# Layer-norm statistics of the graph stage split between ScalarE and VectorE and moved partly into the edge-sort loop, with the far-row semaphore folded into the constants semaphore

A Trainium2 kernel in raw Bass, reviewed for correctness before it was run.

## The reference

~~~python
import numpy as np
import jax
import jax.numpy as jnp
def _softmax(x, axis=-1):
    return jax.nn.softmax(x, axis=axis)
def _gelu(x):
    return jax.nn.gelu(x, approximate=True)
def _silu(x):
    return jax.nn.silu(x)
def _sigmoid(x):
    return jax.nn.sigmoid(x)
def _layernorm(x, axis=-1, eps=1e-05):
    m = jnp.mean(x, axis=axis, keepdims=True)
    v = jnp.var(x, axis=axis, keepdims=True)
    return (x - m) / jnp.sqrt(v + eps)
def _scatter_add(tgt, idx, src, axis=0):
    return tgt.at[idx].add(src)
def _segment_sum(src, seg, n):
    return jax.ops.segment_sum(src, seg, n)
kernel_name = 'mk_gnn_ffn_d1_gnn_r8_130099'
def setup_inputs(seed: int=0):
    np.random.seed(seed)
    _w = jnp.asarray
    def _rec_inputs():
        import jax
        import jax.numpy as jnp
        _gk = jax.random.key(seed)
        x = -0.0006008 + 1.001 * jax.random.normal(jax.random.fold_in(_gk, 1), (6250, 256), jnp.float32)
        _s = jax.random.randint(jax.random.fold_in(_gk, 2), (50000,), 0, 6250, jnp.int32)
        _d = jax.random.randint(jax.random.fold_in(_gk, 3), (50000,), 0, 6250, jnp.int32)
        _loop = jnp.arange(6250, dtype=jnp.int32)
        src = jnp.concatenate([_s, _d, _loop])
        dst = jnp.concatenate([_d, _s, _loop])
        _o = jnp.argsort(dst, stable=True)
        src = src[_o]
        dst = dst[_o]
        return (x, src, dst)
    x, src, dst = _rec_inputs()
    def _L0_gnn_setup():
        import jax, jax.numpy as jnp
        import numpy as np
        N_NODES = 1250
        N_EDGES = 20000
        D = 256
        P = 2.0
        key = jax.random.key(seed)
        k1, k2, k3, k4 = jax.random.split(key, 4)
        X = jax.random.normal(k1, (N_NODES, D), dtype=jnp.float32)
        edge_index = jax.random.randint(k2, (2, N_EDGES), 0, N_NODES, dtype=jnp.int64)
        scale = 1.0 / np.sqrt(D)
        W_root = jax.random.normal(k3, (D, D), dtype=jnp.float32) * scale
        W_neigh = jax.random.normal(k4, (D, D), dtype=jnp.float32) * scale
        b = jnp.zeros((D,), dtype=jnp.float32)
        return {'X': X, 'edge_index': edge_index, 'W_root': W_root, 'W_neigh': W_neigh, 'b': b}
    _L0_gnn_all = _L0_gnn_setup()
    _L0_gnn_in = {k: v for k, v in _L0_gnn_all.items() if k in ('W_root', 'W_neigh', 'b')}
    del _L0_gnn_all
    def _L0_ffn_setup():
        import jax, jax.numpy as jnp
        import numpy as np
        E, D, H, TOP_K = (6, 256, 256, 2)
        ROUTER_H = D // 2
        key = jax.random.key(seed)
        ks = jax.random.split(key, 12)
        s = 1.0 / np.sqrt(D)
        sh = 1.0 / np.sqrt(H)
        sr = 1.0 / np.sqrt(ROUTER_H)
        return {'features': jax.random.normal(ks[0], (8, 512, D), dtype=jnp.float32), 'router_w1': jax.random.uniform(ks[1], (D, ROUTER_H), jnp.float32, -s, s), 'router_b1': jnp.zeros((ROUTER_H,), jnp.float32), 'router_w2': jax.random.uniform(ks[2], (ROUTER_H, E), jnp.float32, -sr, sr), 'router_b2': jnp.zeros((E,), jnp.float32), 'expert_w1': jax.random.uniform(ks[3], (E, D, H), jnp.float32, -s, s), 'expert_b1': jnp.zeros((E, H), jnp.float32), 'expert_w2': jax.random.uniform(ks[4], (E, H, H), jnp.float32, -sh, sh), 'expert_b2': jnp.zeros((E, H), jnp.float32), 'expert_w3': jax.random.uniform(ks[5], (E, H, D), jnp.float32, -sh, sh), 'expert_b3': jnp.zeros((E, D), jnp.float32)}
    _L0_ffn_all = _L0_ffn_setup()
    _L0_ffn_in = {k: v for k, v in _L0_ffn_all.items() if k in ('router_w1', 'router_b1', 'router_w2', 'router_b2', 'expert_w1', 'expert_b1', 'expert_w2', 'expert_b2', 'expert_w3', 'expert_b3')}
    del _L0_ffn_all
    return {'x': x, 'src': src, 'dst': dst, 'L0_gnn_W_root': _L0_gnn_in['W_root'], 'L0_gnn_W_neigh': _L0_gnn_in['W_neigh'], 'L0_gnn_b': _L0_gnn_in['b'], 'L0_ffn_router_w1': _L0_ffn_in['router_w1'], 'L0_ffn_router_b1': _L0_ffn_in['router_b1'], 'L0_ffn_router_w2': _L0_ffn_in['router_w2'], 'L0_ffn_router_b2': _L0_ffn_in['router_b2'], 'L0_ffn_expert_w1': _L0_ffn_in['expert_w1'], 'L0_ffn_expert_b1': _L0_ffn_in['expert_b1'], 'L0_ffn_expert_w2': _L0_ffn_in['expert_w2'], 'L0_ffn_expert_b2': _L0_ffn_in['expert_b2'], 'L0_ffn_expert_w3': _L0_ffn_in['expert_w3'], 'L0_ffn_expert_b3': _L0_ffn_in['expert_b3']}
def reference(x, src, dst, L0_gnn_W_root, L0_gnn_W_neigh, L0_gnn_b, L0_ffn_router_w1, L0_ffn_router_b1, L0_ffn_router_w2, L0_ffn_router_b2, L0_ffn_expert_w1, L0_ffn_expert_b1, L0_ffn_expert_w2, L0_ffn_expert_b2, L0_ffn_expert_w3, L0_ffn_expert_b3):
    import jax
    import jax.numpy as jnp
    def _L0_gnn_ref(X, edge_index, W_root, W_neigh, b):
        import jax, jax.numpy as jnp
        import numpy as np
        N_NODES = 1250
        N_EDGES = 20000
        D = 256
        P = 2.0
        n = X.shape[0]
        row, col = (edge_index[0], edge_index[1])
        ones = jnp.ones((row.shape[0],), dtype=X.dtype)
        deg = jax.ops.segment_sum(ones, row, num_segments=n)
        denom = jnp.maximum(deg, 1.0)[:, None]
        neigh_sum = jax.ops.segment_sum(X[col], row, num_segments=n)
        neigh_mean = neigh_sum / denom
        H = jax.nn.relu(X @ W_root + neigh_mean @ W_neigh + b)
        diffs = jnp.abs(H[row] - H[col]) ** P
        gg = jax.ops.segment_sum(diffs, row, num_segments=n) / denom
        return jnp.tanh(gg)
    def _L0_ffn_ref(features, router_w1, router_b1, router_w2, router_b2, expert_w1, expert_b1, expert_w2, expert_b2, expert_w3, expert_b3):
        import jax, jax.numpy as jnp
        import numpy as np
        E, D, H, TOP_K = (6, 256, 256, 2)
        ROUTER_H = D // 2
        rh = jax.nn.relu(features @ router_w1 + router_b1)
        expert_logits = jax.nn.softmax(rh @ router_w2 + router_b2, axis=-1)
        top_w, top_i = jax.lax.top_k(expert_logits, TOP_K)
        routing_weights = jax.nn.softmax(top_w, axis=-1)
        h1 = jax.nn.relu(jnp.einsum('bsd,edh->bseh', features, expert_w1) + expert_b1)
        h2 = jax.nn.relu(jnp.einsum('bseh,ehf->bsef', h1, expert_w2) + expert_b2)
        expert_out = jnp.einsum('bsef,efo->bseo', h2, expert_w3) + expert_b3
        sel = jnp.take_along_axis(expert_out, top_i[:, :, :, None], axis=2)
        combined = jnp.sum(sel * routing_weights[..., None], axis=2)
        return combined
    edge_index = jnp.stack([src, dst])
    x = x + _L0_gnn_ref(_layernorm(x, axis=-1), edge_index, L0_gnn_W_root, L0_gnn_W_neigh, L0_gnn_b)
    x = x + _L0_ffn_ref(_layernorm(x, axis=-1)[None], L0_ffn_router_w1, L0_ffn_router_b1, L0_ffn_router_w2, L0_ffn_router_b2, L0_ffn_expert_w1, L0_ffn_expert_b1, L0_ffn_expert_w2, L0_ffn_expert_b2, L0_ffn_expert_w3, L0_ffn_expert_b3)[0]
    return x
_drawn_inputs = setup_inputs
def setup_inputs(seed=0):
    import zlib
    import numpy as np
    out = dict(_drawn_inputs(seed))
    spreads = {'L0_gnn_b': (0.0, 0.1),
     'L0_ffn_router_b1': (0.0, 0.1),
     'L0_ffn_router_b2': (0.0, 0.1),
     'L0_ffn_expert_b1': (0.0, 0.767),
     'L0_ffn_expert_b2': (0.0, 0.325),
     'L0_ffn_expert_b3': (0.0, 0.1)}
    factors = {}
    for name, (base, spread) in spreads.items():
        noise = np.random.default_rng([zlib.crc32(name.encode()), seed]).standard_normal(out[name].shape)
        drawn = base * np.exp(spread * noise) if base else spread * noise
        out[name] = jnp.asarray(drawn.astype(out[name].dtype))
    for name, factor in factors.items():
        out[name] = (out[name] * factor).astype(out[name].dtype)
    return out
~~~

## The kernel before

This version passed the check below.

Parts that the change does not touch are left out, as marked.

~~~python
from contextlib import ExitStack
import concourse.bass as bass
from concourse import mybir
F32 = mybir.dt.float32
F16 = mybir.dt.float16
I32 = mybir.dt.int32
I16 = mybir.dt.int16
U32 = mybir.dt.uint32
ALU = mybir.AluOpType
ACT = mybir.ActivationFunctionType
AX_X = mybir.AxisListType.X
P = 128
EPS = 1e-5
SQUARES = 6
HOTS = 6
BANKS = 4
LAG = 3
OFFS = 8
TOP_PAD = 8
GROUP = 4
ALL_ONE = dict(allow_small_or_imprecise_dtypes=True)
class Count:
# ... lines 23 to 27 left out
def gnn_moe_kernel(nc, x, src, dst, w_root, w_neigh, b_gnn, rw1, rb1, rw2, rb2,
                   ew1, eb1, ew2, eb2, ew3, eb3, out):
    N, D = x.shape
    E = src.shape[0]
    NE, _, HID = ew1.shape
    RH = rw1.shape[1]
    KD = D // P
    KH = HID // P
    NB = -(-N // P)
    LAST = N - (NB - 1) * P
    FULL, TAIL = divmod(E, P)
    T = FULL + (TAIL > 0)
    C = 8
    TC = -(-T // C)
    TW = C * TC
    CC, TH, NB2 = 2 * C, TC // 2, 2 * NB
    R8 = 16
    ROW_BITS, LANE_BITS = 4, 7
    assert 1 << ROW_BITS == R8 and 1 << LANE_BITS == P
    RT = P // R8
    GG = -(-((TH * P + 2 * NB * (R8 - 1)) // R8) // P)
    HI = GG * R8
    NT = ((E + NB * (R8 - 1)) // R8 + NB * (RT - 1)) // RT
    NTR = -(-NT // R8) * R8
    SPARE_ROW = NTR * RT
    TJ = -(-NT // P)
    W1 = D + 2
    W2 = 2 * D
    CODE = 256
    HALF = 1024
    SLOTS = 24
    BT = 13
    MR = 14
    BY_POOL = (0, 3)
    FIRST = 12
    DIGIT = 64
    ROWS_T = TC + 4
    BY_ACT = 8
    CH = 7
    NCH = -(-NB // CH)
    HD = 3
    HR, XS = 2, 3
    YB, YG, XR = 4, 6, 4
    SPREAD = 150
    AHEAD = 6
    with ExitStack() as ctx:
        def sb(name, shape, dt=F32):
            return ctx.enter_context(nc.sbuf_tensor(name, shape, dt))
        def sem(name):
            return ctx.enter_context(nc.semaphore(name))
        def flat(a):
            return a.rearrange("p c b -> p (c b)")
        xn_table = nc.dram_tensor("xn_table", [NB * P, D], F32, kind="Internal").ap()
        h_table = nc.dram_tensor("h_table", [NB * P, D], F32, kind="Internal").ap()
        edge_list = nc.dram_tensor("edge_list", [SPARE_ROW + CC * GG * P, R8], F32, kind="Internal").ap()
        block_of = nc.dram_tensor("block_of", [1, P * TJ], I32, kind="Internal").ap()
# ... lines 84 to 162 left out
        ps = [ctx.enter_context(nc.psum_tensor(f"ps{i}", [P, 512], F32)) for i in range(8)]
# ... lines 164 to 166 left out
            at += n
            return big[:, at - n:at]
        lists = carve_sort(CC * HI).rearrange("p (c h) -> p c h", c=CC)
        lowpart = carve_sort(2 * HI).rearrange("p (c h) -> p c h", c=2)
        dest_f = carve_sort(CC * GG).rearrange("p (c g) -> p c g", c=CC)
        dest = carve_sort(CC * GG).bitcast(U32).rearrange("p (c g) -> p c g", c=CC)
        passed = [carve_sort(GG * (NB + 1)).rearrange("p (g b) -> p g b", g=GG) for _ in range(2)]
        loaded_tiles = carve_sort(TJ * P).rearrange("p (j q) -> p j q", j=TJ)
        code_f = carve_sort(TW)
        row_at, jump = (carve_sort(CC * (NB + 1)).rearrange("p (c b) -> p c b", c=CC) for _ in range(2))
        hot_col = carve_sort(BT * 2 * HI).bitcast(F16).rearrange("p (r t a m) -> p r t a m", r=2, t=BT, a=2)
        sorting_end = at
        rows_b, nt_f, end_f, start_f = (small[:, i, :] for i in range(4))
        assert TJ * NB <= 4 * D
        seen = tmp[:, :, :].rearrange("p a n -> p (a n)")[:, 0:TJ * NB].rearrange("p (j b) -> p j b", b=NB)
        ci = arena[:, 0:NT].bitcast(I32)
        cl = arena[:, NT:2 * NT].bitcast(I32)
        tiles_of = edge_list[0:NT * RT, :].rearrange("(k u) e -> k (u e)", u=RT)
        whole, rest = divmod(NT, P)
        per = 512 // P
        by_block = acc.rearrange("p (b w) -> p b w", w=W2)
        mean = arena[:, 0:HD * D].rearrange("p (r d) -> p r d", d=D)
        left = arena[:, HD * D:2 * HD * D].rearrange("p (r d) -> p r d", d=D)
        pre = arena[:, 2 * HD * D:3 * HD * D].rearrange("p (r d) -> p r d", d=D)
        groups = [range(g, min(g + GROUP, NB)) for g in range(0, NB, GROUP)]
        NG = len(groups)
        cut = [0, 4, 7, 10, NG]
        chunks = [range(groups[i][0], groups[j - 1][-1] + 1) for i, j in zip(cut, cut[1:])]
        NS = len(chunks)
        tiles_in = [(2 * P * len(c) + NE * (P - 1)) // P for c in chunks]
        tile0 = [sum(tiles_in[:s]) for s in range(NS + 1)]
        XT = tile0[-1]
        CB, CT = max(len(c) for c in chunks), max(tiles_in)
        assert CT <= P
        W12 = KD * HID + KH * HID + 2 * KH
        REC = W12 + KH * D + D
# ... lines 203 to 225 left out
        NBR = 2 * NE * KH + 1
# ... lines 227 to 253 left out
        WR = 3
# ... lines 255 to 263 left out
        y_in = by_block[:, 0:YG, D:W2]
        y_out = by_block[:, YG:YG + YB, D:W2]
        h1, h2 = (by_block[:, YG + YB + i:YG + YB + i + 2, D:W2] for i in (0, 2))
        assert YG + YB + 4 <= len(chunks[0]) and KH * P == D
        assert HR * GROUP * D + GROUP * P <= late.shape[1]
        y_table = [nc.dram_tensor(f"y_table{s}", [c * P, D], F32, kind="Internal").ap() for s, c in enumerate(tiles_in)]
        chunk_of = [s for s, c in enumerate(tiles_in) for _ in range(c)]
        assert NB <= 2048 and NE * CB <= 256
        s_edges = sem("edges_in")
        s_wg = sem("gnn_weights_in")
        s_const = sem("pool_constants")
        s_zeroed = sem("edge_list_zeroed")
        s_far = sem("far_rows_made")
        s_pads = sem("edge_pads_set")
        s_wide = sem("wide_iota_made")
        s_bucket = sem("buckets_made")
        s_bkt_t = sem("buckets_turned")
        s_bkt_c = sem("turned_buckets_moved")
        s_hot_t = sem("bucket_hot_made")
        s_strip = sem("row_strip_made")
        s_earlier = sem("chunk_masks_made")
        s_cnt = sem("counts_summed")
        s_nrow = sem("totals_and_rows_needed_made")
        s_row0 = sem("totals_carried_first_rows_summed")
        s_digit = sem("base_digits_made")
# ... lines 289 to 387 left out
        N_EDGE_DMA = 2 + 2 * (TAIL > 0)
# ... lines 389 to 398 left out
        def sp_edges(e):
# ... lines 400 to 406 left out
            e.dma_start(bg[:, :], b_gnn.rearrange("(a n) -> a n", a=1)).then_inc(s_wg, 16)
            e.wait_ge(s_const, 5)
            e.dma_start(edge_list[0:SPARE_ROW, :].rearrange("(p k) a -> p (k a)", p=P),
                        local[:, :]).then_inc(s_zeroed, 16)
# ... lines 411 to 415 left out
            e.wait_ge(s_xpad, 1)
            e.dma_start(node[:, 0:NB - 1, :], x[0:(NB - 1) * P, :].rearrange("(b p) d -> p b d", p=P)).then_inc(s_x, 16)
            e.dma_start(node[0:LAST, NB - 1, :], x[(NB - 1) * P:N, :]).then_inc(s_x, 16)
            e.wait_ge(s_seg, 1)
            e.dma_start(block_of.rearrange("a (p j) -> p (a j)", p=P), seg_i[:, :]).then_inc(s_offs, 16)
            e.wait_ge(s_offs, 16)
            e.dma_start(offs[:, :], block_of).then_inc(s_offs, 16)
        def pool_edges(e):
            e.iota(iota[:, :], [[1, P]], base=0, channel_multiplier=0, **ALL_ONE).then_inc(s_const, 1)
            e.iota(seg_k[:, :], [[1, TJ]], base=0, channel_multiplier=TJ, **ALL_ONE).then_inc(s_const, 1)
            e.iota(rownum[:, :], [[P, GG]], base=0, channel_multiplier=1, **ALL_ONE).then_inc(s_const, 1)
            e.memset(ones[:, :], 1.0).then_inc(s_const, 1)
            e.memset(local[:, :], 0.0).then_inc(s_const, 1)
            e.memset(ident[:, :], 0.0).then_inc(s_const, 1)
            e.iota(far[:, :], [[CODE, NT - T]], base=0, channel_multiplier=CODE * ((N - NT + T) // P),
                   **ALL_ONE).then_inc(s_far, 1)
            e.wait_ge(s_const, 6)
            e.affine_select(out=ident[:, :], in_=ident[:, :], compare_op=ALU.not_equal, fill=1.0, base=0,
                            pattern=[[-1, P]], channel_multiplier=1).then_inc(s_const, 1)
            e.affine_select(out=below[:, :], in_=ones[:, :], compare_op=ALU.is_ge, fill=0.0, base=-1,
                            pattern=[[1, P]], channel_multiplier=-1).then_inc(s_const, 1)
            e.memset(to_row, 0.0).then_inc(s_strip, 1)
            e.wait_ge(s_strip, 1)
            for h in range(2):
                e.memset(to_row[:, NB - 1 + h * NB:NB + h * NB], 1.0).then_inc(s_strip, 1)
            e.wait_ge(s_strip, 3)
            e.affine_select(out=to_row[0:TC, NB - 1:NB], in_=to_row[0:TC, NB - 1:NB], compare_op=ALU.is_ge, fill=0.0,
                            base=TH - 1, pattern=[[0, 1]], channel_multiplier=-1).then_inc(s_strip, 1)
            e.affine_select(out=to_row[0:TC, NB2 - 1:NB2], in_=to_row[0:TC, NB2 - 1:NB2], compare_op=ALU.is_ge,
                            fill=0.0, base=-TH, pattern=[[0, 1]], channel_multiplier=1).then_inc(s_strip, 1)
            e.iota(minus, [[-1, NB]], base=0, channel_multiplier=0, **ALL_ONE).then_inc(s_minus_b, 1)
            e.memset(earlier[0:ROWS_T, :], 1.0).then_inc(s_earlier, 1)
            e.wait_ge(s_earlier, 1)
            e.affine_select(out=earlier[0:ROWS_T, :], in_=earlier[0:ROWS_T, :], compare_op=ALU.is_ge, fill=0.0,
                            base=-1, pattern=[[1, TC]], channel_multiplier=-1).then_inc(s_earlier, 1)
            e.wait_ge(s_earlier, 2)
            e.affine_select(out=earlier[0:ROWS_T, TH:TC], in_=earlier[0:ROWS_T, TH:TC], compare_op=ALU.is_ge, fill=0.0,
                            base=-TH, pattern=[[0, TH]], channel_multiplier=1).then_inc(s_earlier, 1)
            for h, weight in enumerate((float(DIGIT), 1.0, float(DIGIT), 1.0)):
                half = earlier[0:ROWS_T, h // 2 * TH:(h // 2 + 1) * TH]
                e.wait_ge(s_earlier, 3 + h)
                e.affine_select(out=half, in_=half, compare_op=ALU.not_equal, fill=weight, base=-(TC + h),
                                pattern=[[0, TH]], channel_multiplier=1).then_inc(s_earlier, 1)
            e.memset(carry, 0.0).then_inc(s_earlier, 1)
            e.affine_select(out=below_b[:, 0:NB], in_=ones[:, 0:NB], compare_op=ALU.is_ge, fill=0.0, base=-1,
                            pattern=[[1, NB]], channel_multiplier=-1).then_inc(s_earlier, 1)
            e.wait_ge(s_const, 8)
            e.affine_select(out=below_b[:, NB:NB2], in_=below[:, NB:NB2], compare_op=ALU.is_ge, fill=0.0, base=-NB,
                            pattern=[[0, NB]], channel_multiplier=1).then_inc(s_earlier, 1)
            e.wait_ge(s_earlier, 10)
            e.affine_select(out=carry, in_=carry, compare_op=ALU.not_equal, fill=1.0, base=-NB, pattern=[[1, NB2]],
                            channel_multiplier=-1).then_inc(s_earlier, 1)
            e.iota(spare_at[:, :], [[GG * P, CC]], base=SPARE_ROW, channel_multiplier=0, **ALL_ONE).then_inc(s_earlier, 1)
            e.wait_ge(s_bucket, 3)
            for b in range(NB):
                if b % 5 in BY_POOL:
                    if b >= MR:
                        e.wait_ge(s_pick, 2 * (b - MR + 1))
                    e.tensor_scalar(mask[b % MR], bucket_h, float(b), None, ALU.is_equal).then_inc(s_mask, 1)
# ... lines 475 to 480 left out
                        e.wait_ge(s_zeroed, 16)
                    else:
                        e.wait_ge(s_scat, 16 * GG * c)
                    for g in range(GG):
                        e.indirect_dma_start(
                            out=edge_list, out_offset=bass.IndirectOffsetOnAxis(ap=dest[:, c, g:g + 1], axis=0),
                            in_=lists[:, c, g * R8:(g + 1) * R8], in_offset=None,
                            compute_op=ALU.add).then_inc(s_scat, 16)
                if c < CC - 1:
                    a, z = (sorting_end + (NB * W2 - sorting_end) * i // CC for i in (c + 1, c + 2))
                    e.memset(acc[:, a:z], 0.0).then_inc(s_cleared, 1)
        def pe_edges(e):
            e.wait_ge(s_const, 8)
            e.wait_ge(s_bucket, 2)
            for c in range(C):
                t = e.transpose(ps[c // 4][0:TC, c % 4 * P:(c % 4 + 1) * P], bucket_f[:, c * TC:(c + 1) * TC], ident[:, :])
                if c % 4 == 3:
                    t.then_inc(s_bkt_t, 1)
            e.wait_ge(s_strip, 5)
            for b in range(NB):
                e.wait_ge(s_hot_t, b + 1)
                for i in range(2):
                    t = e.matmul(ps[2 + i][0:NB2, :], to_row[0:TC, NB - 1 - b:3 * NB - 1 - b],
                                 hot_t[0:TC, b, i * 512:(i + 1) * 512], start=(b == 0), stop=(b == NB - 1))
            t.then_inc(s_cnt, 1)
# ... lines 506 to 547 left out
        def act_edges(e):
            for i in range(2):
                e.wait_ge(s_bkt_t, i + 1)
                e.activation(bucket_t[0:TC, i * 512:(i + 1) * 512], ps[i][0:TC, :], ACT.Copy).then_inc(s_bkt_c, 1)
            e.wait_ge(s_minus_b, 1)
            e.wait_ge(s_bucket, 3)
            made = 0
            for b in range(NB):
                if b % 5 not in BY_POOL:
                    made += 1
                    if made > 2:
                        e.wait_ge(s_maska, made - 2)
                    e.activation(aside[made % 2], bucket_h, ACT.Abs, bias=minus[:, b:b + 1]).then_inc(s_aside, 1)
                    e.wait_ge(s_aside, made)
                    if b >= MR:
                        e.wait_ge(s_pick, 2 * (b - MR + 1))
                    e.activation(mask[b % MR], aside[made % 2], ACT.Relu, bias=ones[:, 0:1], scale=-1.0).then_inc(s_maska, 1)
            e.wait_ge(s_code, 1)
            for k in range(TW // BT):
                c, t = divmod(k, TH // BT)
                r, t0 = k % 2, first_column(k)
                e.wait_ge(s_iscol, k + 1)
                if k >= 2:
                    e.wait_ge(s_sorted, k - 1)
                for u in range(BY_ACT):
                    e.activation(hot_col[:, r, u, 0, :], is_col[:, r, u, :], ACT.Copy,
                                 scale=code_f[:, t0 + u:t0 + u + 1]).then_inc(s_hcola, 1)
                if t == 1 and c:
                    act_low(e, c - 1)
            act_low(e, CC - 1)
        def act_low(e, c):
            e.wait_ge(s_sorted, (c + 1) * TH // BT)
            if c >= 2:
                e.wait_ge(s_list, c - 1)
            e.activation(lowpart[:, c % 2, :], ps[4 + c % 2][:, HI:2 * HI], ACT.Copy).then_inc(s_lowp, 1)
        def dve_edges(e):
            e.memset(src_i[:, FULL:TW], NB * P).then_inc(s_pads, 1)
            e.memset(dst_i[:, FULL:TW], 0).then_inc(s_pads, 1)
            e.wait_ge(s_const, 1)
            e.tensor_copy(iota_h, iota[:, :]).then_inc(s_wide, 1)
            e.wait_ge(s_edges, 16 * N_EDGE_DMA)
            e.tensor_scalar(bucket_i, src_i, 7, None, ALU.logical_shift_right).then_inc(s_bucket, 1)
            e.wait_ge(s_bucket, 1)
# ... lines 591 to 600 left out
            e.wait_ge(s_cnt, 1)
            e.wait_ge(s_const, 5)
            for i in range(2):
                half = slice(i * 512, (i + 1) * 512)
# ... lines 605 to 630 left out
            for h in range(2):
                e.tensor_tensor(nrow_wide[0:NB2, h, :, :],
                                ident[0:NB2, h * NB:(h + 1) * NB].unsqueeze(1).to_broadcast([NB2, C, NB]),
                                fill_t.unsqueeze(2).to_broadcast([NB2, C, NB]), ALU.mult).then_inc(s_nrow, 1)
            e.wait_ge(s_v, v.up())
            e.tensor_scalar(need_i, need_i, ROW_BITS, None, ALU.logical_shift_right).then_inc(s_v, 1)
# ... lines 637 to 643 left out
            e.wait_ge(s_row0, 4)
            e.scalar_tensor_tensor(off_t, ps[4][0:NB2, 0:C], float(R8), from_t, ALU.mult, ALU.subtract).then_inc(s_v, 1)
            for h in range(2):
                e.tensor_copy(flat(nrow[:, h * C:(h + 1) * C, :]), ps[5 + h][:, 0:C * NB]).then_inc(s_v, 1)
# ... lines 648 to 676 left out
            e.wait_ge(s_v, v.up())
            e.tensor_copy(high, bucket_i.unsqueeze(2).to_broadcast([P, TW, 2])).then_inc(s_v, 1)
            e.wait_ge(s_v, v.up())
            e.tensor_scalar(bucket_i, dst_i, 3, 8, ALU.bitwise_and, ALU.logical_shift_left).then_inc(s_v, 1)
            e.tensor_scalar(other_i, src_i, P - 1, None, ALU.bitwise_and).then_inc(s_v, 1)
            e.memset(low_h[:, FULL:TW], 0.0).then_inc(s_v, 1)
            e.wait_ge(s_v, v.up(3))
            e.scalar_tensor_tensor(low_h[:, 0:FULL], bucket_i[:, 0:FULL], 1.0, other_i[:, 0:FULL], ALU.add,
# ... lines 685 to 690 left out
            e.wait_ge(s_v, v.n)
            e.tensor_copy(low, low_h.unsqueeze(2).to_broadcast([P, TW, 2])).then_inc(s_v, 1)
            v.up()
            for b in range(NB):
# ... lines 695 to 698 left out
                for i in range(2):
# ... lines 700 to 703 left out
                    e.copy_predicated(slot_f[:, half], mask[b % MR][:, half].bitcast(I16),
                                      ps[b % 4 * 2 + i][:, 0:TW // 2]).then_inc(s_pick, 1)
            e.wait_ge(s_pick, 2 * NB)
            e.tensor_copy(slot_i, slot_f).then_inc(s_v, 1)
# ... lines 708 to 713 left out
            e.wait_ge(s_v, v.up())
            e.tensor_copy(lane_of, lane_i.unsqueeze(2).to_broadcast([P, TW, 2])).then_inc(s_v, 1)
            e.tensor_tensor(col_of, slot_i.unsqueeze(2).to_broadcast([P, TW, 2]),
                            low3.unsqueeze(2).to_broadcast([P, TW, 2]), ALU.add).then_inc(s_v, 1)
            e.wait_ge(s_v, v.up(2))
            e.memset(before[:, 0, :], 0.0).then_inc(s_v, 1)
# ... lines 720 to 734 left out
            e.wait_ge(s_v, v.up())
            e.tensor_scalar(start_f, start_f, float(RT), None, ALU.mult).then_inc(s_v, 1)
            e.wait_ge(s_v, v.up())
            e.tensor_tensor(move, before, start_f.unsqueeze(1).to_broadcast([P, CC, NB]), ALU.add).then_inc(s_v, 1)
# ... lines 739 to 752 left out
            e.tensor_copy(code_f, high[:, :, 0]).then_inc(s_code, 1)
            e.memset(node[:, NB - 1, :], 0.0).then_inc(s_xpad, 1)
            e.wait_ge(s_wide, 1)
            for k in range(TW // BT):
# ... lines 757 to 763 left out
                if k >= 2:
                    e.wait_ge(s_sorted, k - 1)
                e.tensor_tensor(paired(hot_lane[:, r, :, :]), counted(BT, P), across(lane_of, t0, BT, P),
                                ALU.is_equal).then_inc(s_hlane, 1)
                e.wait_ge(s_iscol, k + 1)
                for i, part, u in ((0, high, BY_ACT), (1, low, 0)):
                    e.tensor_tensor(paired(hot_col[:, r, u:BT, i, :]), paired(is_col[:, r, u:BT, :]),
                                    across(part, t0 + u, BT - u, HI), ALU.mult).then_inc(s_hcold, 1)
                if t == 2 and c:
                    dve_list(e, c - 1)
                if t == 3:
                    dve_rows(e, c)
            dve_list(e, CC - 1)
            e.tensor_tensor(seen, end_f.unsqueeze(1).to_broadcast([P, TJ, NB]),
                            seg_k[:, :].unsqueeze(2).to_broadcast([P, TJ, NB]), ALU.is_le).then_inc(s_v, 1)
            e.wait_ge(s_v, v.up())
            e.tensor_reduce(seg[:, :], seen, AX_X, ALU.add).then_inc(s_v, 1)
            e.wait_ge(s_v, v.up())
            e.tensor_scalar(seg[:, :], seg[:, :], float(NB - 1), None, ALU.min).then_inc(s_v, 1)
            e.wait_ge(s_v, v.up())
            e.tensor_scalar(seg_i[:, :], seg[:, :], float(W2), None, ALU.mult).then_inc(s_seg, 1)
        def dve_list(e, c):
            e.wait_ge(s_lowp, c + 1)
            e.scalar_tensor_tensor(lists[:, c, :], ps[4 + c % 2][:, 0:HI], float(HALF), lowpart[:, c % 2, :],
                                   ALU.mult, ALU.add).then_inc(s_list, 1)
        def dve_rows(e, c):
            shape = [P, GG, NB + 1]
            a = passed[c % 2]
            if c == 0:
                e.wait_ge(s_const, 3)
            e.tensor_tensor(a, row_at[:, c, :].unsqueeze(1).to_broadcast(shape),
                            rownum[:, :].unsqueeze(2).to_broadcast(shape), ALU.is_le).then_inc(s_v, 1)
            e.wait_ge(s_v, v.up())
            e.tensor_tensor(a, a, jump[:, c, :].unsqueeze(1).to_broadcast(shape), ALU.mult).then_inc(s_v, 1)
            e.wait_ge(s_v, v.up())
            e.tensor_reduce(dest_f[:, c, :], a, AX_X, ALU.add).then_inc(s_v, 1)
            e.wait_ge(s_v, v.up())
            e.tensor_tensor(dest[:, c, :], dest_f[:, c, :], rownum[:, :], ALU.add).then_inc(s_dest, 1)
        def sp_nodes(e):
            e.wait_ge(s_scat, 16 * CC * GG)
            e.wait_ge(s_dest, CC)
            e.dma_start(loaded_tiles[:, 0:whole, :],
                        tiles_of[0:whole * P, :].rearrange("(j p) q -> p j q", p=P)).then_inc(s_lists, 16)
            if rest:
                e.dma_start(loaded_tiles[0:rest, whole, :], tiles_of[whole * P:NT, :]).then_inc(s_lists, 16)
            for i in XN_ORDER:
                b0, b1 = i * CH, min(NB, i * CH + CH)
                e.wait_ge(*xn_made(b1 - 1))
                e.dma_start(xn_table[b0 * P:b1 * P, :].rearrange("(b p) d -> p b d", p=P),
                            node[:, b0:b1, :]).then_inc(s_xnout, 16)
        BY_SCALE = (1, 4)
        XN_ORDER = (0, 1, 2, 3, 4, 5, 6)
        assert NCH == len(XN_ORDER)
        def xn_made(b):
            if b // CH in BY_SCALE:
                return s_xna, sum(1 for a in range(b + 1) if a // CH in BY_SCALE)
            return s_xn, sum(1 for a in range(b + 1) if a // CH not in BY_SCALE)
        def act_nodes(e):
            e.wait_ge(s_var, 1)
            e.activation(nsc[:, 1, :], nsc[:, 0, :], ACT.Sqrt).then_inc(s_root, 1)
            e.wait_ge(s_minus, 1)
            for b in range(NB):
                if b // CH in BY_SCALE:
                    e.activation(node[:, b, :], node[:, b, :], ACT.Identity, bias=nsc[:, 2, b:b + 1],
                                 scale=rstd[:, b:b + 1]).then_inc(s_xna, 1)
        def dve_rsqrt(e, b0, n):
            var, root, quot = (nsc[:, i, b0:b0 + n] for i in range(3))
            e.reciprocal(quot, root).then_inc(s_v, 1)
            e.wait_ge(s_v, v.up())
            e.tensor_tensor(quot, quot, var, ALU.mult).then_inc(s_v, 1)
            e.wait_ge(s_v, v.up())
            e.tensor_tensor(root, root, quot, ALU.add).then_inc(s_v, 1)
            e.wait_ge(s_v, v.up())
            e.tensor_scalar(root, root, 0.5, None, ALU.mult).then_inc(s_v, 1)
            e.wait_ge(s_v, v.up())
            e.reciprocal(rstd[:, b0:b0 + n], root).then_inc(s_v, 1)
            e.wait_ge(s_v, v.up())
        def dve_nodes(e):
            e.wait_ge(s_x, 32)
            for b in range(NB):
                e.bn_stats(stats[:, b, :], node[:, b, :]).then_inc(s_v, 1)
            e.wait_ge(s_v, v.up(NB))
            for b in range(NB):
                e.bn_aggr(mv[:, b, :], stats[:, b, :]).then_inc(s_v, 1)
            e.wait_ge(s_v, v.up(NB))
            e.tensor_scalar(nsc[:, 0, :], mv[:, :, 1], EPS, None, ALU.add).then_inc(s_var, 1)
            e.wait_ge(s_root, 1)
            dve_rsqrt(e, 0, NB)
            e.scalar_tensor_tensor(nsc[:, 2, :], mv[:, :, 0], -1.0, rstd[:, :], ALU.mult, ALU.mult).then_inc(s_minus, 1)
            for b in range(NB):
                if b // CH not in BY_SCALE:
                    e.tensor_scalar(node[:, b, :], node[:, b, :], mv[:, b, 0:1], rstd[:, b:b + 1], ALU.subtract,
                                    ALU.mult).then_inc(s_xn, 1)
            e.wait_ge(s_listT, 1)
            e.wait_ge(s_sorted, TW // BT)
            for i in range(-(-TJ // per)):
                a, z = i * 512, min(NT, (i + 1) * 512)
                e.tensor_copy(ci[:, a:z], ps[i][:, 0:z - a]).then_inc(s_v, 1)
                v.up()
            e.wait_ge(s_v, v.n)
            e.wait_ge(s_far, 1)
            e.tensor_copy(aside_t[:, :], ci[:, T:NT]).then_inc(s_v, 1)
            e.wait_ge(s_v, v.up())
            e.scalar_tensor_tensor(aside_t[:, :], aside_t[:, :], 0.0, far[:, :], ALU.is_equal, ALU.mult).then_inc(s_v, 1)
            e.wait_ge(s_v, v.up())
            e.tensor_tensor(ci[:, T:NT], ci[:, T:NT], aside_t[:, :], ALU.add).then_inc(s_v, 1)
            e.wait_ge(s_v, v.up())
            e.tensor_scalar(cl, ci, CODE - 1, None, ALU.bitwise_and).then_inc(s_v, 1)
            e.tensor_scalar(idx[:, :], ci.bitcast(U32), 8, None, ALU.logical_shift_right).then_inc(s_idx, 1)
            e.wait_ge(s_v, v.up())
            e.tensor_scalar(local[:, 0:NT], cl, -1.0, None, ALU.add).then_inc(s_v, 1)
            e.wait_ge(s_idx, 1)
            e.wait_ge(s_v, v.up())
# ... lines 877 to 881 left out
        STRIDE = NT // (NB + 2)
# ... lines 883 to 889 left out
        def pool_pass(e, i):
            table, ring = ((xn_table, SLOTS), (h_table, SLOTS - SQUARES))[i]
            if i == 0:
                e.wait_ge(s_idx, 1)
                e.wait_ge(s_xnout, 16 * NCH)
                e.wait_ge(s_one, 1)
            else:
                e.wait_ge(s_hout, 16 * NCH)
                e.wait_ge(s_mP, NB)
            for k in range(NT):
# ... lines 900 to 906 left out
                if i and k == AHEAD:
                    e.wait_ge(s_mclr, NB)
                    e.iota(lane_no, [[0, 1]], base=0, channel_multiplier=1, **ALL_ONE).then_inc(s_pad, 1)
                    e.memset(logits, -1e30).then_inc(s_pad, 1)
        def act_pass(e, i):
# ... lines 912 to 989 left out
        def act_root(e, b):
            if b < NB:
                e.wait_ge(s_rT, b + 1)
                if b >= 2:
                    e.wait_ge(s_rP, b - 1)
                e.activation(lhs[:, b % 2, 0:D], ps[4 + b % 2][:, 0:D], ACT.Copy).then_inc(s_rL, 1)
            if b:
                a = b - 1
                e.wait_ge(s_rP, a + 1)
                if a == 0:
                    e.wait_ge(s_xnout, 16 * NCH)
                e.activation(node[:, a, :], ps[6 + a % 2][:, 0:D], ACT.Copy).then_inc(s_rA, 1)
        def dve_h(e):
            e.wait_ge(s_add[0], NT)
            e.tensor_copy(deg[:, :], by_block[:, :, D]).then_inc(s_deg, 1)
            e.wait_ge(s_deg, 1)
            e.tensor_scalar(rden[:, :], deg[:, :], 1.0, None, ALU.max).then_inc(s_v, 1)
            e.wait_ge(s_v, v.up())
            e.reciprocal(rden[:, :], rden[:, :]).then_inc(s_v, 1)
            e.tensor_scalar(deg[:, :], deg[:, :], -0.5, None, ALU.mult).then_inc(s_deg, 1)
            e.wait_ge(s_v, v.up())
            for b in range(-1, NB):
                if b + 1 < NB:
# ... lines 1013 to 1015 left out
                    e.tensor_scalar(mean[:, a % HD, :], by_block[:, a, 0:D], rden[:, a:a + 1], None,
                                    ALU.mult).then_inc(s_mean, 1)
                if b >= 1:
                    dve_pre(e, b - 1)
            dve_pre(e, NB - 1)
        def dve_pre(e, b):
# ... lines 1022 to 1024 left out
            if b >= HD:
                e.wait_ge(s_h, b - HD + 1)
            e.tensor_tensor(pre[:, b % HD, :], ps[HD + b % HD][:, 0:D], node[:, b, :], ALU.add).then_inc(s_pre, 1)
        def pool_h(e):
            e.wait_ge(s_deg, 2)
            for b in range(NB):
                e.memset(by_block[:, b, D:W2], 0.0)
                e.wait_ge(s_h, b + 1)
                e.tensor_scalar(by_block[:, b, 0:D], node[:, b, :], deg[:, b:b + 1], None, ALU.mult).then_inc(s_mclr, 1)
        def pe_h(e):
            for b in range(NB + 1):
# ... lines 1036 to 1054 left out
        def act_h(e):
            for b in range(NB + 1):
                if b < NB:
                    e.wait_ge(s_mT, b + 1)
                    if b >= HD:
                        e.wait_ge(s_mP, b - HD + 1)
                    e.activation(left[:, b % HD, :], ps[b % HD][:, 0:D], ACT.Copy).then_inc(s_mL, 1)
                if b:
                    a = b - 1
                    e.wait_ge(s_pre, a + 1)
                    e.activation(node[:, a, :], pre[:, a % HD, :], ACT.Relu).then_inc(s_h, 1)
        def sp_h(e):
            for i in range(NCH):
                b0, b1 = i * CH, min(NB, i * CH + CH)
                e.wait_ge(s_h, b1)
                e.dma_start(h_table[b0 * P:b1 * P, :].rearrange("(b p) d -> p b d", p=P),
                            node[:, b0:b1, :]).then_inc(s_hout, 16)
        SORT = ((0,), (1,), (2,), (3, "sums"), (4,), (5,), (6,), (7,), (8,), (9, "places"), (10,), (11, "places"), (12,))
        SORT_SLOWLY = ((0,), (1, 2), (3,), ("sums",), (4,), (5,), (6,), (7,), (8,), (9,), ("places",), (10,), (11,),
# ... lines 1074 to 1194 left out
        N_EW = 16 * (1 + 3 * NE)
# ... lines 1196 to 1199 left out
        def sp_records(e):
            e.wait_ge(s_hout, 16 * NCH)
            e.wait_ge(s_mclr, NB)
            e.wait_ge(s_mP, NB)
# ... lines 1204 to 1263 left out
        def sp_end(e):
            e.wait_ge(s_out, 16 * (sum(1 for g in groups if min(g[-1] + 1, NB - 1) > g[0]) + 1))
            e.wait_ge(s_hout, 16 * NCH)
            e.wait_ge(s_xnout, 16 * NCH)
            e.wait_ge(s_offs, 32)
            e.wait_ge(s_zeroed, 16)
# ... lines 1270 to 1302 left out
        def dve_last(e):
            e.wait_ge(s_add[1], NT)
            place_of = {}
            for stage, n, *step in plan:
# ... lines 1307 to 1334 left out
                elif stage == "back":
                    for c in range(2):
# ... lines 1337 to 1340 left out
                        e.scalar_tensor_tensor(x1[:, n, :], y_in[:, i % YG, :], gate[:, c, n:n + 1], x1[:, n, :],
                                               ALU.mult, ALU.add).then_inc(s_acc, 1)
        def dve_variation(e, g):
            b0, n = groups[g][0], len(groups[g])
            s_part, q_part = (by_block[:, b0:b0 + n, i * D:(i + 1) * D] for i in range(2))
            e.wait_ge(s_hin[g % HR], 16 * (g // HR + 1))
            e.tensor_tensor(s_part, s_part, h_again[:, g % HR, 0:n, :], ALU.mult).then_inc(s_u, 1)
            e.wait_ge(s_u, g + 1)
            e.scalar_tensor_tensor(s_part, s_part, -2.0, q_part, ALU.mult, ALU.add).then_inc(s_vv, 1)
            if g == NG - 1:
                e.wait_ge(s_vv, NG)
                e.memset(q_part, 0.0).then_inc(s_vv, 1)
        def dve_x1(e, g):
# ... lines 1354 to 1358 left out
            for b in groups[g]:
                e.bn_stats(stats[:, b, :], x1[:, b, :]).then_inc(s_stat, 1)
        def dve_route(e, g, step):
            if g in span_of:
                b0, n = span_of[g]
                if step == 0:
                    e.wait_ge(s_stat, b0 + n)
                    for b in range(b0, b0 + n):
                        e.bn_aggr(mv[:, b, :], stats[:, b, :]).then_inc(s_v, 1)
                    e.wait_ge(s_v, v.up(n))
                    e.tensor_scalar(nsc[:, 0, b0:b0 + n], mv[:, b0:b0 + n, 1], EPS, None, ALU.add).then_inc(s_ag, 1)
                elif step == 1:
                    e.wait_ge(s_sq2, span_no[g] + 1)
                    dve_rsqrt(e, b0, n)
                    e.scalar_tensor_tensor(shift[:, b0:b0 + n], mv[:, b0:b0 + n, 0], -1.0, rstd[:, b0:b0 + n],
                                           ALU.mult, ALU.mult).then_inc(s_shift, 1)
            if step == 5:
                b0, n = groups[g][0], len(groups[g])
# ... lines 1377 to 1383 left out
        def dve_sort(e, s, step):
# ... lines 1385 to 1399 left out
            if step == 0:
# ... lines 1401 to 1403 left out
                for i in range(n):
                    e.max(top[:, i, :], lg[:, i, :]).then_inc(s_v, 1)
                v.up(n)
            elif step == 1:
# ... lines 1408 to 1415 left out
            elif step == 3:
# ... lines 1417 to 1420 left out
                e.wait_ge(s_v, v.up())
                e.tensor_tensor(s_p2, s_p2, s_p1, ALU.mult).then_inc(s_v, 1)
                e.wait_ge(s_v, v.up())
                e.tensor_tensor(s_d, s_p2, s_p1, ALU.subtract).then_inc(s_so, 1)
# ... lines 1425 to 1432 left out
            elif step == 4:
# ... lines 1434 to 1437 left out
                e.wait_ge(s_v, v.up())
                e.tensor_tensor(gate[:, 1, b0:b0 + n], s_w2, gate[:, 0, b0:b0 + n], ALU.mult).then_inc(s_v, 1)
                v.up()
                e.wait_ge(s_sob, s + 1)
# ... lines 1442 to 1446 left out
            elif step == 5:
# ... lines 1448 to 1461 left out
                e.wait_ge(s_v, v.up())
                e.scalar_tensor_tensor(off, first_t, float(P), prev, ALU.mult, ALU.subtract).then_inc(s_v, 1)
                e.wait_ge(s_v, v.up())
            elif step == 6:
# ... lines 1466 to 1471 left out
                for c in range(2):
                    e.tensor_tensor(is_[c], is_[c], plc, ALU.mult).then_inc(s_v, 1)
                e.wait_ge(s_v, v.up(2))
                for c in range(2):
# ... lines 1476 to 1745 left out
_INS = ["x", "src", "dst", "L0_gnn_W_root", "L0_gnn_W_neigh", "L0_gnn_b", "L0_ffn_router_w1", "L0_ffn_router_b1",
        "L0_ffn_router_w2", "L0_ffn_router_b2", "L0_ffn_expert_w1", "L0_ffn_expert_b1", "L0_ffn_expert_w2",
        "L0_ffn_expert_b2", "L0_ffn_expert_w3", "L0_ffn_expert_b3"]
def kernel(**inputs):
# ... lines 1750 to 1754 left out
    for name in _INS:
        a = np.ascontiguousarray(inputs[name])
        arrays[f"in_{name}"] = a
        args.append(nc.dram_tensor(f"in_{name}", a.shape, mybir.dt.from_np(a.dtype), kind="ExternalInput").ap())
    args.append(nc.dram_tensor("result", arrays["in_x"].shape, F32, kind="ExternalOutput").ap())
# ... lines 1760 to 1763 left out
~~~

## The change

The first layer norm used to run wholly after the edge sort, mostly on VectorE. This version lets ScalarE compute sums and centred squares for the first 21 node blocks while the sort loop is still running, using accumulator outputs and `lhs` as a throwaway destination. The other 28 blocks keep `bn_stats`, in two groups of 14, so that square roots, scaling and statistics overlap. ScalarE now scales 35 blocks and VectorE 14; `s_far` gives up its semaphore to `s_asum`, and the far-row iota counts on `s_const`.

~~~diff
--- before.py
+++ after.py
@@ -56,8 +56,9 @@
     CODE = 256
     HALF = 1024
     SLOTS = 24
     BT = 13
+    NA, SUMS_AT = 21, 16
     MR = 14
     BY_POOL = (0, 3)
     FIRST = 12
     DIGIT = 64
@@ -175,8 +176,10 @@
         code_f = carve_sort(TW)
         row_at, jump = (carve_sort(CC * (NB + 1)).rearrange("p (c b) -> p c b", c=CC) for _ in range(2))
         hot_col = carve_sort(BT * 2 * HI).bitcast(F16).rearrange("p (r t a m) -> p r t a m", r=2, t=BT, a=2)
         sorting_end = at
+        square_to = lhs[:, :, 0:D]
+        assert SUMS_AT + 2 * NA + 5 <= TW // BT
         rows_b, nt_f, end_f, start_f = (small[:, i, :] for i in range(4))
         assert TJ * NB <= 4 * D
         seen = tmp[:, :, :].rearrange("p a n -> p (a n)")[:, 0:TJ * NB].rearrange("p (j b) -> p j b", b=NB)
         ci = arena[:, 0:NT].bitcast(I32)
@@ -272,9 +275,9 @@
         s_edges = sem("edges_in")
         s_wg = sem("gnn_weights_in")
         s_const = sem("pool_constants")
         s_zeroed = sem("edge_list_zeroed")
-        s_far = sem("far_rows_made")
+        s_asum = sem("node_sums_by_act")
         s_pads = sem("edge_pads_set")
         s_wide = sem("wide_iota_made")
         s_bucket = sem("buckets_made")
         s_bkt_t = sem("buckets_turned")
@@ -427,10 +430,10 @@
             e.memset(ones[:, :], 1.0).then_inc(s_const, 1)
             e.memset(local[:, :], 0.0).then_inc(s_const, 1)
             e.memset(ident[:, :], 0.0).then_inc(s_const, 1)
             e.iota(far[:, :], [[CODE, NT - T]], base=0, channel_multiplier=CODE * ((N - NT + T) // P),
-                   **ALL_ONE).then_inc(s_far, 1)
-            e.wait_ge(s_const, 6)
+                   **ALL_ONE).then_inc(s_const, 1)
+            e.wait_ge(s_const, 7)
             e.affine_select(out=ident[:, :], in_=ident[:, :], compare_op=ALU.not_equal, fill=1.0, base=0,
                             pattern=[[-1, P]], channel_multiplier=1).then_inc(s_const, 1)
             e.affine_select(out=below[:, :], in_=ones[:, :], compare_op=ALU.is_ge, fill=0.0, base=-1,
                             pattern=[[1, P]], channel_multiplier=-1).then_inc(s_const, 1)
@@ -458,9 +461,9 @@
                                 pattern=[[0, TH]], channel_multiplier=1).then_inc(s_earlier, 1)
             e.memset(carry, 0.0).then_inc(s_earlier, 1)
             e.affine_select(out=below_b[:, 0:NB], in_=ones[:, 0:NB], compare_op=ALU.is_ge, fill=0.0, base=-1,
                             pattern=[[1, NB]], channel_multiplier=-1).then_inc(s_earlier, 1)
-            e.wait_ge(s_const, 8)
+            e.wait_ge(s_const, 9)
             e.affine_select(out=below_b[:, NB:NB2], in_=below[:, NB:NB2], compare_op=ALU.is_ge, fill=0.0, base=-NB,
                             pattern=[[0, NB]], channel_multiplier=1).then_inc(s_earlier, 1)
             e.wait_ge(s_earlier, 10)
             e.affine_select(out=carry, in_=carry, compare_op=ALU.not_equal, fill=1.0, base=-NB, pattern=[[1, NB2]],
@@ -489,9 +492,9 @@
                 if c < CC - 1:
                     a, z = (sorting_end + (NB * W2 - sorting_end) * i // CC for i in (c + 1, c + 2))
                     e.memset(acc[:, a:z], 0.0).then_inc(s_cleared, 1)
         def pe_edges(e):
-            e.wait_ge(s_const, 8)
+            e.wait_ge(s_const, 9)
             e.wait_ge(s_bucket, 2)
             for c in range(C):
                 t = e.transpose(ps[c // 4][0:TC, c % 4 * P:(c % 4 + 1) * P], bucket_f[:, c * TC:(c + 1) * TC], ident[:, :])
                 if c % 4 == 3:
@@ -573,9 +576,27 @@
                     e.activation(hot_col[:, r, u, 0, :], is_col[:, r, u, :], ACT.Copy,
                                  scale=code_f[:, t0 + u:t0 + u + 1]).then_inc(s_hcola, 1)
                 if t == 1 and c:
                     act_low(e, c - 1)
+                act_stats(e, k - SUMS_AT)
             act_low(e, CC - 1)
+        def act_stats(e, i):
+            if 0 <= i < NA:
+                if i == 0:
+                    e.wait_ge(s_x, 32)
+                if i >= 2:
+                    e.wait_ge(s_asum, i - 1)
+                e.activation(square_to[:, i % 2, :], node[:, i, :], ACT.Copy, accum_out=stats[:, i, 0:1]).then_inc(s_asum, 1)
+            elif i == NA:
+                e.wait_ge(s_asum, NA)
+                e.activation(mv[:, 0:NA, 0], stats[:, 0:NA, 0], ACT.Copy, scale=-1.0 / D).then_inc(s_asum, 1)
+            elif NA < i <= 2 * NA:
+                b = i - NA - 1
+                e.wait_ge(s_asum, max(NA + 1, i - 1))
+                e.activation(square_to[:, i % 2, :], node[:, b, :], ACT.Square, bias=mv[:, b, 0:1],
+                             accum_out=stats[:, b, 1:2]).then_inc(s_asum, 1)
+            elif i == 2 * NA + 3:
+                act_norm_root(e, 0)
         def act_low(e, c):
             e.wait_ge(s_sorted, (c + 1) * TH // BT)
             if c >= 2:
                 e.wait_ge(s_list, c - 1)
@@ -772,8 +793,15 @@
                 if t == 2 and c:
                     dve_list(e, c - 1)
                 if t == 3:
                     dve_rows(e, c)
+                if k == SUMS_AT + 2 * NA + 2:
+                    e.wait_ge(s_asum, 2 * NA + 1)
+                    e.tensor_scalar(nsc[:, 0, 0:NA], stats[:, 0:NA, 1], 1.0 / D, EPS, ALU.mult, ALU.add).then_inc(s_var, 1)
+                if k == SUMS_AT + 2 * NA + 4:
+                    e.wait_ge(s_root, 1)
+                    dve_rsqrt(e, 0, NA)
+                    e.tensor_tensor(nsc[:, 2, 0:NA], mv[:, 0:NA, 0], rstd[:, 0:NA], ALU.mult).then_inc(s_minus, 1)
             dve_list(e, CC - 1)
             e.tensor_tensor(seen, end_f.unsqueeze(1).to_broadcast([P, TJ, NB]),
                             seg_k[:, :].unsqueeze(2).to_broadcast([P, TJ, NB]), ALU.is_le).then_inc(s_v, 1)
             e.wait_ge(s_v, v.up())
@@ -810,23 +838,30 @@
                 b0, b1 = i * CH, min(NB, i * CH + CH)
                 e.wait_ge(*xn_made(b1 - 1))
                 e.dma_start(xn_table[b0 * P:b1 * P, :].rearrange("(b p) d -> p b d", p=P),
                             node[:, b0:b1, :]).then_inc(s_xnout, 16)
-        BY_SCALE = (1, 4)
+        BY_SCALE = (0, 1, 2, 3, 4)
         XN_ORDER = (0, 1, 2, 3, 4, 5, 6)
-        assert NCH == len(XN_ORDER)
+        NORMS = ((0, NA), (NA, NA + 2 * CH), (NA + 2 * CH, NB))
+        assert NCH == len(XN_ORDER) and NA == 3 * CH
         def xn_made(b):
             if b // CH in BY_SCALE:
                 return s_xna, sum(1 for a in range(b + 1) if a // CH in BY_SCALE)
             return s_xn, sum(1 for a in range(b + 1) if a // CH not in BY_SCALE)
+        def act_norm_root(e, g):
+            a, z = NORMS[g]
+            e.wait_ge(s_var, g + 1)
+            e.activation(nsc[:, 1, a:z], nsc[:, 0, a:z], ACT.Sqrt).then_inc(s_root, 1)
         def act_nodes(e):
-            e.wait_ge(s_var, 1)
-            e.activation(nsc[:, 1, :], nsc[:, 0, :], ACT.Sqrt).then_inc(s_root, 1)
-            e.wait_ge(s_minus, 1)
             for b in range(NB):
                 if b // CH in BY_SCALE:
+                    e.wait_ge(s_minus, 1 if b < NA else 2)
                     e.activation(node[:, b, :], node[:, b, :], ACT.Identity, bias=nsc[:, 2, b:b + 1],
                                  scale=rstd[:, b:b + 1]).then_inc(s_xna, 1)
+                if b == 2 * CH - 1:
+                    act_norm_root(e, 1)
+                if b == NA + CH - 1:
+                    act_norm_root(e, 2)
         def dve_rsqrt(e, b0, n):
             var, root, quot = (nsc[:, i, b0:b0 + n] for i in range(3))
             e.reciprocal(quot, root).then_inc(s_v, 1)
             e.wait_ge(s_v, v.up())
@@ -837,20 +872,35 @@
             e.tensor_scalar(root, root, 0.5, None, ALU.mult).then_inc(s_v, 1)
             e.wait_ge(s_v, v.up())
             e.reciprocal(rstd[:, b0:b0 + n], root).then_inc(s_v, 1)
             e.wait_ge(s_v, v.up())
+        def dve_stats(e, a, z):
+            for b in range(a, z):
+                e.bn_stats(stats[:, b, :], node[:, b, :]).then_inc(s_v, 1)
+            v.up(z - a)
+        def dve_variance(e, a, z):
+            e.wait_ge(s_v, v.n)
+            for b in range(a, z):
+                e.bn_aggr(mv[:, b, :], stats[:, b, :]).then_inc(s_v, 1)
+            e.wait_ge(s_v, v.up(z - a))
+            e.tensor_scalar(nsc[:, 0, a:z], mv[:, a:z, 1], EPS, None, ALU.add).then_inc(s_var, 1)
+        def dve_scale(e, g):
+            a, z = NORMS[g]
+            e.wait_ge(s_root, g + 1)
+            dve_rsqrt(e, a, z - a)
+            e.scalar_tensor_tensor(nsc[:, 2, a:z], mv[:, a:z, 0], -1.0, rstd[:, a:z], ALU.mult,
+                                   ALU.mult).then_inc(s_minus, 1)
         def dve_nodes(e):
             e.wait_ge(s_x, 32)
-            for b in range(NB):
-                e.bn_stats(stats[:, b, :], node[:, b, :]).then_inc(s_v, 1)
-            e.wait_ge(s_v, v.up(NB))
-            for b in range(NB):
-                e.bn_aggr(mv[:, b, :], stats[:, b, :]).then_inc(s_v, 1)
-            e.wait_ge(s_v, v.up(NB))
-            e.tensor_scalar(nsc[:, 0, :], mv[:, :, 1], EPS, None, ALU.add).then_inc(s_var, 1)
-            e.wait_ge(s_root, 1)
-            dve_rsqrt(e, 0, NB)
-            e.scalar_tensor_tensor(nsc[:, 2, :], mv[:, :, 0], -1.0, rstd[:, :], ALU.mult, ALU.mult).then_inc(s_minus, 1)
+            (_, a0), (_, a1), (_, a2) = NORMS
+            early = a1 + CH // 2
+            dve_stats(e, a0, a1)
+            dve_variance(e, a0, a1)
+            dve_stats(e, a1, early)
+            dve_scale(e, 1)
+            dve_stats(e, early, a2)
+            dve_variance(e, a1, a2)
+            dve_scale(e, 2)
             for b in range(NB):
                 if b // CH not in BY_SCALE:
                     e.tensor_scalar(node[:, b, :], node[:, b, :], mv[:, b, 0:1], rstd[:, b:b + 1], ALU.subtract,
                                     ALU.mult).then_inc(s_xn, 1)
@@ -860,9 +910,9 @@
                 a, z = i * 512, min(NT, (i + 1) * 512)
                 e.tensor_copy(ci[:, a:z], ps[i][:, 0:z - a]).then_inc(s_v, 1)
                 v.up()
             e.wait_ge(s_v, v.n)
-            e.wait_ge(s_far, 1)
+            e.wait_ge(s_const, 7)
             e.tensor_copy(aside_t[:, :], ci[:, T:NT]).then_inc(s_v, 1)
             e.wait_ge(s_v, v.up())
             e.scalar_tensor_tensor(aside_t[:, :], aside_t[:, :], 0.0, far[:, :], ALU.is_equal, ALU.mult).then_inc(s_v, 1)
             e.wait_ge(s_v, v.up())
~~~

## The check

The check is the build for the chip, then a run in the instruction-level simulator with its race detector on. The run must end, and the outputs must be finite and agree with the reference within bounds. The ways it can end:

A. it passes
B. a data race: two accesses to the same memory (SBUF, PSUM or DRAM) that nothing orders, a PSUM bank conflict among them
C. a semaphore race: a wait that different increments can meet, or an increment or clear that is not ordered with a wait and can change what the wait sees
D. deadlock or hang: instructions wait on each other for ever, whether the build finds the cycle, the simulator stops, or the run times out
E. NaN or inf turns up in an output or on the way
F. wrong values: finite, but they differ from the reference by more than the check allows
G. a read of memory that was never written or still holds another tile's data, or an access out of bounds
H. the build refuses the kernel: no space, an operand or instruction that the hardware rules do not allow, or a check of the builder such as low-precision accumulation
I. the chip stops the program with an error

## The review, before the run

Sizes: NB=49, TW=832, BT=13, so the sort loop has 64 trips. NA=21, SUMS_AT=16 and CH=7. The assertion `SUMS_AT + 2 * NA + 5 <= TW // BT` reads 63 <= 64. NORMS is (0,21), (21,35), (35,49).

**s_asum.** Steps i=0..20 run at k=16..36, i=21 at k=37, and i=22..42 at k=38..58. That gives 21+1+21 = 43 increments, all from ScalarE.
- The sum steps wait for i-1, so step i-2 has left the same half of `square_to`.
- Step 21 waits for 21 before reading all the sums.
- Square steps wait for `max(NA + 1, i - 1)`: 22 for i=22 and 23, which covers `mv`, then 23 for i=24, which covers step 22 on the same half.
- VectorE waits for `2 * NA + 1` = 43 at k=60. All matches.

**Deadlock inside the loop.** VectorE at k=60 needs ScalarE's k=58, which needs from other engines only `s_iscol` 59 and `s_sorted` 57. ScalarE's root at k=61 needs `s_var` 1, given at VectorE k=60. VectorE at k=62 needs `s_root` 1 and, through `dve_list(14)`, `s_lowp` 15; ScalarE issues both at k=61, `act_low` first. No cycle.

`s_x` 32 is now awaited at k=16. SP issues those loads after `s_xpad`, which VectorE raises before its loop, and before SP waits for `s_seg`. The hidden SP lines in front precede an `s_xpad` wait that already existed.

**After the loop.** `s_var`, `s_root` and `s_minus` each count to 3 in group order.
- ScalarE scales blocks 0..13 on `s_minus` 1, takes root 1 on `s_var` 2, then scales 14..20.
- It waits for `s_minus` 2 from block 21, and takes root 2 after block 27 on `s_var` 3.
- VectorE needs root 1 only for `dve_scale(e, 1)` and makes `s_var` 3 after that. This order resolves.

**s_v accounting.** `dve_stats` adds its increments to `v` without waiting. `dve_variance` waits for `v.n` before any `bn_aggr`. The three `bn_stats` before `dve_scale(e, 1)` are counted by the following `v.up()` waits. In the loop, `dve_rows` leaves `v` balanced before `dve_rsqrt`.

**In-place scaling of node.** Blocks below 21 are read by ScalarE's own sums and squares, closed by 43 → `s_var` → `s_root` → `s_minus` 1. Blocks 21..34 are read by `bn_stats` before `s_var` 2 and overwritten after `s_minus` 2. Blocks 35..48 are read and scaled by VectorE. `xn_made` gives `s_xna` 7..35 for chunks 0..4, and `s_xn` 7 and 14 for chunks 5 and 6.

**Sign and numerics.** For b<21, `mv[:, b, 0]` holds minus the mean, so Square sees x-mean. The bias is `mv * rstd` with no extra -1. For b>=21 the mean is positive and `dve_scale` multiplies by -1. VectorE's subtracting scale touches only b>=35. The two-pass variance divided by D, plus EPS, matches the reference.

**s_const.** far is the 7th increment, ident's select the 8th, and below the 9th. The Pool waits become 7 and 9, PE becomes 9, and the far reader waits for 7. Thresholds 1, 3 and 5 refer to earlier items and stay right.

**Reuse of lhs, stats, mv, nsc.** Later `act_root` writes of `lhs` follow ScalarE's wait on `s_minus`, which implies all 43 steps done. Concurrent accesses to `nsc` and `rstd` are on disjoint columns.

**PSUM and legality.** No new bank is touched. The added operands are fp32 SBUF with legal strides. The accumulator outputs are consumed only behind a semaphore, never by plain program order; the Trainium skill's VectorE page reports that an unguarded accumulator read can be stale.

**Least trusted.** The declarations of `lhs`, `stats`, `mv`, `nsc`, `rstd` and `small` are not shown. If one shared bytes with a sort buffer such as `end_f`, the earlier use would race or corrupt values. No visible line shows such sharing: the sort scratch shown comes from `carve_sort`, `small` and `tmp`. `node` is already free at `s_xpad`.

Chances: A 0.77, B 0.08, C 0.02, D 0.03, E 0.02, F 0.04, G 0.01, H 0.03, I 0.00.

Forecast: A.

## The result

The version passed the check. It also gave the right result on a Trainium2 chip.

## An earlier try

An earlier version of this change failed with a data race:

~~~text
RaceCondition: Single-core race (core 0)
WRITE(late) without proper synchronization with prior op WRITE(late) which is Activation instruction #200, but this WRITE is only synchronized with Activation instructions through #191.
Prior Instruction I-40349 : ACT Activation wait:S[x_in]>=32 out=[dt.float32@late_set+2048:[[3328, 128], [1, 256]], dt.float32@stats_set:[[294, 128], [1, 1]]] in=[dt.float32@node_set:[[12544, 128], [1, 256]], 0, 1, 0] func=ActivationFunctionType.Copy  update:S[node_sums_by_act]++1
Current Instruction I-40363 : ACT Activation out=[dt.float32@late_set+2048:[[3328, 128], [1, 256]], dt.float32@stats_set+6:[[294, 128], [1, 1]]] in=[dt.float32@node_set+256:[[12544, 128], [1, 256]], 0, 1, 0] func=ActivationFunctionType.Copy  update:S[node_sums_by_act]++1
~~~

From that version to this one:

~~~diff
--- before.py
+++ after.py
@@ -171,19 +171,19 @@
         lowpart = carve_sort(2 * HI).rearrange("p (c h) -> p c h", c=2)
         dest_f = carve_sort(CC * GG).rearrange("p (c g) -> p c g", c=CC)
         dest = carve_sort(CC * GG).bitcast(U32).rearrange("p (c g) -> p c g", c=CC)
         passed = [carve_sort(GG * (NB + 1)).rearrange("p (g b) -> p g b", g=GG) for _ in range(2)]
         loaded_tiles = carve_sort(TJ * P).rearrange("p (j q) -> p j q", j=TJ)
         code_f = carve_sort(TW)
         row_at, jump = (carve_sort(CC * (NB + 1)).rearrange("p (c b) -> p c b", c=CC) for _ in range(2))
         hot_col = carve_sort(BT * 2 * HI).bitcast(F16).rearrange("p (r t a m) -> p r t a m", r=2, t=BT, a=2)
         sorting_end = at
-        square_to = lhs[:, 0, 0:D]
+        square_to = lhs[:, :, 0:D]
         assert SUMS_AT + 2 * NA + 5 <= TW // BT
         rows_b, nt_f, end_f, start_f = (small[:, i, :] for i in range(4))
         assert TJ * NB <= 4 * D
         seen = tmp[:, :, :].rearrange("p a n -> p (a n)")[:, 0:TJ * NB].rearrange("p (j b) -> p j b", b=NB)
         ci = arena[:, 0:NT].bitcast(I32)
         cl = arena[:, NT:2 * NT].bitcast(I32)
         tiles_of = edge_list[0:NT * RT, :].rearrange("(k u) e -> k (u e)", u=RT)
         whole, rest = divmod(NT, P)
         per = 512 // P
@@ -577,27 +577,28 @@
                                  scale=code_f[:, t0 + u:t0 + u + 1]).then_inc(s_hcola, 1)
                 if t == 1 and c:
                     act_low(e, c - 1)
                 act_stats(e, k - SUMS_AT)
             act_low(e, CC - 1)
         def act_stats(e, i):
             if 0 <= i < NA:
                 if i == 0:
                     e.wait_ge(s_x, 32)
-                e.activation(square_to, node[:, i, :], ACT.Copy, accum_out=stats[:, i, 0:1]).then_inc(s_asum, 1)
+                if i >= 2:
+                    e.wait_ge(s_asum, i - 1)
+                e.activation(square_to[:, i % 2, :], node[:, i, :], ACT.Copy, accum_out=stats[:, i, 0:1]).then_inc(s_asum, 1)
             elif i == NA:
                 e.wait_ge(s_asum, NA)
                 e.activation(mv[:, 0:NA, 0], stats[:, 0:NA, 0], ACT.Copy, scale=-1.0 / D).then_inc(s_asum, 1)
             elif NA < i <= 2 * NA:
                 b = i - NA - 1
-                if b == 0:
-                    e.wait_ge(s_asum, NA + 1)
-                e.activation(square_to, node[:, b, :], ACT.Square, bias=mv[:, b, 0:1],
+                e.wait_ge(s_asum, max(NA + 1, i - 1))
+                e.activation(square_to[:, i % 2, :], node[:, b, :], ACT.Square, bias=mv[:, b, 0:1],
                              accum_out=stats[:, b, 1:2]).then_inc(s_asum, 1)
             elif i == 2 * NA + 3:
                 act_norm_root(e, 0)
         def act_low(e, c):
             e.wait_ge(s_sorted, (c + 1) * TH // BT)
             if c >= 2:
                 e.wait_ge(s_list, c - 1)
             e.activation(lowpart[:, c % 2, :], ps[4 + c % 2][:, HI:2 * HI], ACT.Copy).then_inc(s_lowp, 1)
         def dve_edges(e):
~~~

## Which parts matter

Each of these was run through the same check:

- the change without its part at lines 577 to 776 (from `act_low(e, CC - 1)`) of the kernel before: deadlocked ("DeadlockException: Deadlock detected! / simulate(): machine quiescent with 29 timeline(s) still parked — deadlock: /   core 0 I-16796: parked on SemWait { wait: SyncWait { sync_type: semaphore, id: 142, ant_name: Some("roots_taken"), wait_mode: sem_ge_imm, wait_value: Some(2), wait_reg: None }, receive_overhead_ns: 7 }")

## Why

**The scratch destination `square_to`.** This is the place where the earlier try failed. There, every sum step wrote `lhs[:, 0, 0:D]` and nothing ordered one write against the next. The race report names two ScalarE Copies with the same `late_set+2048` destination: `stats_set` with `node_set` (i=0) and `stats_set+6` with `node_set+256` (i=1).

The numbers in the report can be counted out. ScalarE issues 2 bucket copies, 29 blocks of two mask activations, and 16 trips of 8 `hot_col` copies. With 3 `act_low` copies at trips 5, 9 and 13, that makes 2 + 58 + 128 + 3 = 191 by the end of trip 15. Trip 16 adds 8 copies, and its sum step is #200. In trip 17 the wait `s_sorted` >= 16 reaches back only to trip 15, which fits "only synchronized ... through #191". Program order on ScalarE therefore does not order two writes for the detector.

The cure has two parts. `square_to[:, i % 2, :]` alternates halves, and `e.wait_ge(s_asum, i - 1)` proves step i-2 done. By the same counting, alternation alone would fall one instruction short. At trip 18 `s_sorted` >= 17 reaches the copies of trip 16, #199, and not the sum step #200 behind them (not run).

**Square steps.** `max(NA + 1, i - 1)` gives 22 at i=22 and i=23, which covers the write of `mv` at step 21. It gives 23 at i=24, which covers step 22 on the same half. A plain `i - 1` would give 21 at i=22, and the bias could be read before `mv` is written (not run).

**Root and scale handshake.** `s_var`, `s_root` and `s_minus` rise in group order, and group 0 comes from inside the sort loop. VectorE raises `s_var` at trip 60, ScalarE takes the root at trip 61, and VectorE raises `s_minus` at trip 62. All fit in 64 trips.

The run without the lines that begin at `act_low(e, CC - 1)` deadlocked, parked on `roots_taken` with value 2.
- On VectorE, `dve_scale(e, 1)` waits for `s_root` 2 and raises `s_minus` only afterwards.
- On ScalarE, `act_nodes` begins at b=0 with a wait for `s_minus` 1, and `act_norm_root(e, 1)` stands behind it, after b=13.
- With group 0 gone, each engine waits for the other. The name `roots_taken` is matched to `s_root` by its wait value, since that declaration is not shown.

**Normalising `node` in place.** Blocks below 21 are overwritten after `s_minus` 1. That follows VectorE's wait for `s_asum` 43, the full count of 21 + 1 + 21 steps. Blocks 21 to 34 are overwritten after `s_minus` 2, which follows their `bn_stats`.

**Sign.** For blocks below 21, `scale=-1.0 / D` stores minus the mean, so the bias is `mv * rstd` with no extra minus. The VectorE path that subtracts `mv` serves only blocks 35 to 48, where `mv` holds the mean itself and not its negative. Putting chunk 0, 1 or 2 on that path would add the mean instead of subtracting it (not run).

**`s_const`.** The far-row iota is the 7th increment, so the two selects become 8 and 9. Left at 8, Pool's wait before `below_b` would prove only the select on `ident` done and not the one that makes `below` (not run); whether Pool's `s_earlier` waits in between would cover it is not shown.

**What is not settled.** Lines around the `iscol` producer and the order in which the stage functions are called are left out. The passing run covers them, but it does not show which line does the ordering.

## On a chip

The result states that this version also gave the right values on a Trainium2 chip, so correctness there is not left open for the tested input. The effect on run time is not shown by anything; the ScalarE calls shown between the three `Sqrt` activations are `Copy` and `Identity`, which the Trainium skill's page "ScalarE: Activation LUTs" lists as present in every table set, so by that page the split need not add a table switch (about 2.66 µs each).

## The review in hindsight

The forecast of A was right. The deciding step was "The sum steps wait for i-1, so step i-2 has left the same half of `square_to`", together with the check of `max(NA + 1, i - 1)`. That is exactly the place where the earlier try raced, and the review checked the values around the hand-over: i=21, 22, 23 and 24.

The paragraph on the order after the loop also holds: it places root 1 behind `s_minus` 1, and the run with the in-loop part removed locks up where that order predicts, on a wait for `roots_taken` 2.

There was one modest gap. The review did not work out whether the sort loop's own waits already order the scratch writes, so it credited the explicit `s_asum` wait without showing that it is needed. The count of ScalarE instructions per trip against `s_sorted` would have shown it. The place named as least trusted, shared storage behind buffers whose declarations are not shown, turned out harmless; the race report puts `lhs` in `late_set`, apart from `stats_set` and `node_set`.

## What to carry to other kernels

A throwaway output is still a write: when an activation is run only for its accumulator, its main destination needs a wait or an explicit drain between reuses, even when one engine issues all of them. Do not assume that waits already in the loop cover a new instruction; count which instruction of the earlier trip they actually prove done. When one stage's work is split between two places, follow the first handshake of the chain, because later groups can lock up if the group that primes it is missing.
